# A change to a kernel

A Trainium2 kernel in raw Bass. Each change is traced through the code before it is run; then its result is given, and at the end why.

## The inputs

From the reference program:

~~~python
kernel_name = 'mk_flamingo_gated_d1_seqx_r8_a2ba96'
~~~

The reference program's inputs, by name, type and shape:

~~~text
x: float32 [4, 256, 256]
ctx_1024: float32 [4, 256, 128]
fside_BxSx2_0: float32 [4, 256, 2]
g_xattn: float32 [1]
g_ffn: float32 [1]
L0_xattn_Wq: float32 [256, 256]
L0_xattn_Wkv: float32 [128, 512]
L0_xattn_Wout: float32 [256, 256]
L0_xattn_bout: float32 [256]
L0_ffn_sw1: float32 [2, 256, 176]
L0_ffn_sb1: float32 [2, 176]
L0_ffn_sw2: float32 [2, 176, 256]
L0_ffn_sb2: float32 [2, 256]
L0_ffn_rw1: float32 [32, 256, 176]
L0_ffn_rb1: float32 [32, 176]
L0_ffn_rw2: float32 [32, 176, 256]
L0_ffn_rb2: float32 [32, 256]
L0_ffn_router_w: float32 [256, 32]
L0_ffn_router_b: float32 [32]
~~~

## The kernel

This version passes the check below. Parts that the changes do not touch are left out, as marked.

~~~python
from contextlib import ExitStack
import numpy as np
import concourse.bass as bass
from concourse import mybir
ALU = mybir.AluOpType
ACT = mybir.ActivationFunctionType
AX = mybir.AxisListType
F32 = mybir.dt.float32
F32R = mybir.dt.float32r
BF16 = mybir.dt.bfloat16
U32 = mybir.dt.uint32
I32 = mybir.dt.int32
# ... lines 13 to 18 left out
):
# ... lines 20 to 23 left out
    NT = B * N // P
# ... lines 25 to 38 left out
    TOPK = 6
# ... lines 40 to 43 left out
    X_ID, X_EXP, X_GATE = D, D + 1, D + 1 + TOPK
    ROW = D + 16
    NB = (TOK * TOPK + NE * (P - 1)) // P
# ... lines 47 to 52 left out
    with ExitStack() as keep:
        def sb(name, shape, dt=F32, where=keep):
            return where.enter_context(nc.sbuf_tensor(name, shape, dt))
        def sem(name):
            return keep.enter_context(nc.semaphore(name))
# ... lines 58 to 90 left out
        dif, ex = (sb(n, [P, NT, TOPK]) for n in ("dif", "ex"))
# ... lines 92 to 100 left out
        slot = sb("slot", [P, NT, TOPK], U32)
# ... lines 102 to 111 left out
        probs = [sa(f"probs{i}", [P, TB, GH, N]) for i in range(2)]
        oT = [sa(f"oT{i}", [P, N]) for i in range(2)]
        rden = [sa(f"rden{i}", [P, TB, 2, GH]) for i in range(2)]
        wq_sb = sa("wq_sb", [P, KD, D])
        wkv_sb = sa("wkv_sb", [P, 2 * D])
        ctx_sb = sa("ctx_sb", [P, NT, C])
        pos_sb = sa("pos_sb", [P, NT, 2])
        ang = sa("ang", [P, 2, NT * 4])
        turns = sa("turns", [P, 2, NT * 4])
        trig = sa("trig", [P, 2, NT, 4])
        cos8 = sa("cos8", [P, NT, 4, 2])
        sin8 = sa("sin8", [P, NT, 4, 2])
        xn = sa("xn", [P, B, TB, D])
        xnT = sa("xnT", [P, B, TB, KD, P])
        ctxT = sa("ctxT", [P, NT, P])
        qk32 = [sa(f"qk32{i}", [P, 2, TB, D]) for i in range(2)]
        Vpairs = Vx[:, :, :, :].rearrange("p n (m s h) r -> p n m s h r", s=2, h=GH)
        attnT = [Vx[:, n].rearrange("p h r -> p (h r)")[:, 0:TB * D].rearrange("p (t k q) -> p t k q", t=TB, k=KD)
                 for n in (0, 3)]
        turned = [v[:, :, :, :].rearrange("p t h n -> p (t h n)").rearrange("p (n s t c) -> p n s t c", n=2, s=2, t=TB)
                  for v in probs]
        v_flat = Vx[:, :, :, :].rearrange("p n h r -> p (n h r)")
        XROW_AT, CHOSEN_AT = TB * D, 3 * H * HR + TB * D
        PLACED_AT = XROW_AT + NT * ROW
        xrow = v_flat[:, XROW_AT:PLACED_AT].rearrange("p (n c) -> p n c", c=ROW)
        placed = v_flat[:, PLACED_AT:PLACED_AT + TB * TOPK * NE].rearrange("p (t k e) -> p t k e", t=TB, k=TOPK)
        marks = v_flat[:, CHOSEN_AT:CHOSEN_AT + TB * TOPK * NE].bitcast(BF16).rearrange("p (i t k e) -> p i t k e", i=2, t=TB, k=TOPK)
        chosen = [marks[:, i] for i in range(2)]
        assert PLACED_AT + TB * TOPK * NE <= 3 * H * HR and CHOSEN_AT + TB * TOPK * NE <= 4 * H * HR
        xT32 = attn[:, :, :].rearrange("p (b t) d -> p b (t d)", t=TB).rearrange("p b (k n) -> p b k n", k=KD)
        counted = blank[:, 0:(TB + 1) * NE].rearrange("p (t e) -> p t e", e=NE)
        roundup = blank[:, P:P + NE]
        halfsum = placed[:, 0, :, :].rearrange("p k e -> p (k e)")[:, 0:TB * TOPK * NE // 4].bitcast(BF16).rearrange(
            "p (t k e) -> p t k e", t=TB, k=TOPK // 2)
        HS_AT = 6 * H * HR
        hs = [v_flat[:, at:at + NS * HID] for at in (HS_AT, HS_AT + NS * HID)]
        HST_AT = HS_AT + 2 * NS * HID
        hsT = [v_flat[:, at:at + SHT * P].rearrange("p (t n) -> p t n", n=P) for at in (HST_AT, HST_AT + SHT * P)]
        early.close()
        w2 = sb("w2", [P, NE, 2, D])
        assert w2.shape[1] * 2 * D == 2 * NT * H * HR
        sb("hole", [P, NT, H, HR])
        xs = [sb(f"xs{i}", [P, ROW]) for i in range(ROWS_AHEAD)]
        xT = [sb(f"xT{i}", [P, KD, P]) for i in range(3)]
        hb = [sb(f"hb{i}", [P, HID]) for i in range(2)]
        hT = [sb(f"hT{i}", [P, 2, P]) for i in range(2)]
        gate = [sb(f"gate{i}", [P, 1]) for i in range(2)]
        gated = [sb(f"gated{i}", [P, TOPK]) for i in range(2)]
        ob = [sb(f"ob{i}", [P, D]) for i in range(SUMS)]
        upto_j = sb("upto_j", [P, P])
        later = sb("later", [P, NBP], BF16)
        be_i = sb("be_i", [P, NBP], I32)
        be = sb("be", [P, NBP])
        is_be = sb("is_be", [NE, NBP])
        b1b = sb("b1b", [P, 2, NBP])
        sb("spare", [P, SPARE])
        w1 = sb("w1", [P, KD, NE * HID])
        acc = w1[:, :, :].rearrange("p k n -> p (k n)")[:, 0:SUMS * NT * D].rearrange("p (s t d) -> p s t d", s=SUMS, t=NT)
        xd = nc.dram_tensor("rows_by_block", [NB * P, ROW], F32, kind="Internal").ap()
        yd = [nc.dram_tensor(f"sum{i}", [TOK + P, D], F32, kind="Internal").ap() for i in range(SUMS)]
        res = x_sb
        psum = keep.enter_context(nc.psum_tensor("psum", [P, 8, BANK], F32))
        banks = [psum[:, i, :] for i in range(8)]
        x_ld = [sem(f"x_ld{b}") for b in range(B)]
        ctx_ld = [sem(f"ctx_ld{b}") for b in range(B)]
        pos_ld, wq_ld, wkv_ld, gate_ld, out_w_ld, ws_ld, w1_ld, w2_ld = (
            sem(n) for n in ("pos_ld", "wq_ld", "wkv_ld", "gate_ld", "out_w_ld", "ws_ld", "w1_ld", "w2_ld"))
        warm = sem("warm")
        turn_mul = sem("turn_mul")
        ident_ok, pads_ok, pool_step = sem("ident_ok"), sem("pads_ok"), sem("pool_step")
        v_pads_ok = sem("v_pads_ok")
        dve_step, act_step = sem("dve_step"), sem("act_step")
        consts_ok, var_ok, root_ok, rstd_ok = (sem(n) for n in ("consts_ok", "var_ok", "root_ok", "rstd_ok"))
        ang_ok, trig_ok, xn_ok, xT_mm, xT_ok, cT_mm, cT_ok = (
            sem(n) for n in ("ang_ok", "trig_ok", "xn_ok", "xT_mm", "xT_ok", "cT_mm", "cT_ok"))
        q_mm, kv_mm, rot_ok, qkv_read, hi_ok, lo_ok, v_ok = (
            sem(n) for n in ("q_mm", "kv_mm", "rot_ok", "qkv_read", "hi_ok", "lo_ok", "v_ok"))
        t_mm, t_ok, s_mm, s_max, mhi_ok, m_ok, t2_mm, q2_ok, st_mm, exp_ok, pv_mm, o_ok, ot_mm, rd_ok, norm_ok = (
            sem(n) for n in ("t_mm", "t_ok", "s_mm", "s_max", "mhi_ok", "m_ok", "t2_mm", "q2_ok",
                             "st_mm", "exp_ok", "pv_mm", "o_ok", "ot_mm", "rd_ok", "norm_ok"))
        aT_mm, aT_ok, pj_mm, xn2_ok, x2T_mm, x2T_ok, lg_mm, lg_ok, pj_ok, xb_ok = (
            sem(n) for n in ("aT_mm", "aT_ok", "pj_mm", "xn2_ok", "x2T_mm", "x2T_ok", "lg_mm", "lg_ok", "pj_ok", "xb_ok"))
        blank_ok, id_ok, ramps_ok, blank_st = (sem(n) for n in ("blank_ok", "id_ok", "ramps_ok", "blank_st"))
        dif_ok, ex_ok, mask_ok, masks_ok, rk_mm, row_ok, slot_ok, dealt = (
            sem(n) for n in ("dif_ok", "ex_ok", "mask_ok", "masks_ok", "rk_mm", "row_ok", "slot_ok", "dealt"))
        raw_ok, ch_ok = sem("raw_ok"), sem("ch_ok")
        nstep_ok, at8_ok, exp_row_ok, rk_ok, had_ok, upto_ok, placed_ok, pool_placed = (
            sem(n) for n in ("nstep_ok", "at8_ok", "exp_row_ok", "rk_ok", "had_ok", "upto_ok", "placed_ok", "pool_placed"))
        later_ok, be_mm, be_ok, isbe_ok, b1_mm, b1_ok = (
            sem(n) for n in ("later_ok", "be_mm", "be_ok", "isbe_ok", "b1_mm", "b1_ok"))
        gfh_ok, ones_ok, sh_mm, hs_ok, st2_mm, hsT_ok, so_mm, shared_ok = (
            sem(n) for n in ("gfh_ok", "ones_ok", "sh_mm", "hs_ok", "st2_mm", "hsT_ok", "so_mm", "shared_ok"))
        xs_ld = [sem(f"xs_ld{i}") for i in range(ROWS_AHEAD)]
        xb_mm, xbT_ok, hb_mm, hb_ok, hbT_mm, hT_ok, o_mm, gate_ok, ob_ok = (
            sem(n) for n in ("xb_mm", "xbT_ok", "hb_mm", "hb_ok", "hbT_mm", "hT_ok", "o_mm", "gate_ok", "ob_ok"))
        summed = [sem(f"summed{i}") for i in range(SUMS)]
        sum_ld = [[sem(f"sum_ld{i}_{b}") for b in range(B)] for i in range(SUMS)]
        sum_ok, stored = sem("sum_ok"), sem("stored")
        norm0_ok = sem("norm0_ok")
        A_CT, A_XT, A_Q, A_WARM = banks[0:2], banks[6:8], banks[0:2], banks[7]
        A_KV = [psum[:, 2:4, :], psum[:, 4:6, :]]
        S_BANK, ST_BANK, O_BANK, T_BANK, T2_BANK = banks[0:3], banks[3:5], banks[5], banks[6], banks[7]
        C_AT = [[T_BANK, T_BANK] for b in range(B - 1)] + [[S_BANK[0], T2_BANK]]
        C_PJ = [[T_BANK, T_BANK] for b in range(B - 1)] + [[S_BANK[0], S_BANK[1]]]
        C_XT, C_LG = [T_BANK] * (B - 1) + [T2_BANK], [T_BANK[:, 0:TB * NE]] * (B - 1) + [T2_BANK[:, 0:TB * NE]]
        C_RK = [v[:, 0:TB * NE] for v in (T_BANK, T_BANK, O_BANK, O_BANK[:, P:2 * P])]
        C_UP = [v[:, TB * NE:(TB + 1) * NE] for v in (T_BANK, T_BANK, O_BANK, O_BANK[:, P:2 * P])]
        C_BE = O_BANK[:, 0:NBP]
        C_B1 = [O_BANK[:, N + c * P:N + c * P + NBP] for c in range(2)]
        assert (TB + 1) * NE <= P and B * NE == P
        SH_BANK, SHT_BANK = banks[2:4], [banks[4], banks[1]]
        SO_BANK = [banks[6][:, 0:D], banks[0][:, 0:D]]
        XT_BANK, H_BANK, HT_BANK, Y_BANK = [banks[6], banks[3]], [banks[0], banks[7]], banks[1:3], banks[4:6]
        ATTN_STEPS = [NG * (b + 1) + 5 for b in range(B - 1)]
        EARLY = B - 2
        PROJ_AT = [14, 23, 30]
        PROJ_STEPS = {14: (0, 0), 15: (0, 1), 23: (1, 0), 24: (1, 1), 30: (2, 0)}
        ROWS_AT = [18, 27]
        ROWS_STEPS = {v: b for b, v in enumerate(ROWS_AT)}
        SCORE_STEPS = {v + 1: b for b, v in enumerate(ROWS_AT)}
        COUNT_AT = [22, 31]
        COUNT_STEPS = {v: b for b, v in enumerate(COUNT_AT)}
        SB, STB = len(S_BANK), len(ST_BANK)
        OUT_BANK = T2_BANK[:, N:2 * N]
        LAST_ST = {GROUPS - 2: [ST_BANK[0], ST_BANK[1], S_BANK[0], S_BANK[1]],
                   GROUPS - 1: [S_BANK[2], ST_BANK[0], ST_BANK[1], S_BANK[0]]}
        def st_bank(g, n):
            return LAST_ST[g][n] if g in LAST_ST else ST_BANK[n % STB]
        xf = x.rearrange("b (t p) d -> p (b t) d", p=P)
        of = out.rearrange("b (t p) d -> p (b t) d", p=P)
        def rows_to_partitions(v, n):
            return v.partition_broadcast(n)
        block = keep.enter_context(nc.Block())
        @block.sync
        def _(sp):
            cf = ctx.rearrange("b (t p) c -> p (b t) c", p=P)
            def load_rows(b):
                sp.dma_start(x_sb[:, TB * b:TB * b + TB, :], xf[:, TB * b:TB * b + TB, :]).then_inc(x_ld[b], 16)
            def load_context(b):
                sp.dma_start(ctx_sb[:, TB * b:TB * b + TB, :], cf[:, TB * b:TB * b + TB, :]).then_inc(ctx_ld[b], 16)
            load_context(0)
            load_rows(0)
            sp.dma_start(wkv_sb[:, :], wkv).then_inc(wkv_ld, 16)
            load_context(1)
            load_rows(1)
            sp.dma_start(wq_sb[:, :, :], wq.rearrange("(k p) n -> p k n", p=P)).then_inc(wq_ld, 16)
            load_context(2)
            load_context(3)
            load_rows(2)
            load_rows(3)
            sp.dma_start(gx[:, :], rows_to_partitions(g_xattn, P)).then_inc(gate_ld, 16)
            sp.dma_start(gf[:, :], rows_to_partitions(g_ffn, P)).then_inc(gate_ld, 16)
            sp.dma_start(wout_sb[:, :, :], wout.rearrange("(k p) n -> p k n", p=P)).then_inc(out_w_ld, 16)
            sp.dma_start(rtw_sb[:, :, :], router_w.rearrange("(k p) n -> p k n", p=P)).then_inc(out_w_ld, 16)
            sp.dma_start(bout_sb[:, :], rows_to_partitions(bout, P)).then_inc(out_w_ld, 16)
            sp.dma_start(rtb_sb[:, :], rows_to_partitions(router_b, P)).then_inc(out_w_ld, 16)
            sp.dma_start(rb1_sb[:, :], rb1).then_inc(ws_ld, 16)
            for k in range(KD):
                sp.dma_start(w1s[:, k, :].rearrange("p (e h) -> p e h", h=HID),
                             sw1.rearrange("e (k p) h -> p k e h", p=P)[:, k]).then_inc(ws_ld, 16)
            sflat1 = sb1.rearrange("e h -> (e h)")
            for t in range(SHT):
                rows = P if t < SFULL else SREST
                sp.dma_start(b1s[0:rows, t:t + 1], sflat1[t * P:t * P + rows].rearrange("(p a) -> p a", a=1)).then_inc(ws_ld, 16)
            sflat2 = sw2.rearrange("e h n -> (e h) n")
            sp.dma_start(w2s[:, 0:SFULL, :], sflat2[0:SFULL * P, :].rearrange("(t p) n -> p t n", p=P)).then_inc(ws_ld, 16)
            sp.dma_start(w2s[0:SREST, SFULL, :], sflat2[SFULL * P:NS * HID, :]).then_inc(ws_ld, 16)
            sp.dma_start(w2s[SREST:SREST + NS, SFULL, :], sb2).then_inc(ws_ld, 16)
            sp.wait_ge(blank_ok, 1)
            sp.dma_start(xd.rearrange("(n p) c -> p n c", p=P),
                         blank[:, :].unsqueeze(1).to_broadcast([P, NB, ROW])).then_inc(blank_st, 16)
            for i in range(SUMS):
                sp.dma_start(yd[i].rearrange("(n p) c -> p n c", p=P),
                             blank[:, 0:D].unsqueeze(1).to_broadcast([P, NT + 1, D])).then_inc(blank_st, 16)
            sp.wait_ge(q_mm, B)
            sp.wait_ge(kv_mm, TB * B)
            sp.wait_ge(turn_mul, 2 * B)
            sp.wait_ge(qkv_read, B)
            sp.wait_ge(lo_ok, 2 * B)
            for k in range(KD):
                sp.dma_start(w1[:, k, :].rearrange("p (e h) -> p e h", h=HID),
                             rw1.rearrange("e (k p) h -> p k e h", p=P)[:, k]).then_inc(w1_ld, 16)
            def load_second(e0, e1):
                for c in range(2):
                    sp.dma_start(w2[0:HC, e0:e1, c, :],
                                 rw2[e0:e1, c * HC:(c + 1) * HC, :].rearrange("e p n -> p e n")).then_inc(w2_ld, 16)
            for b in range(B):
                sp.wait_ge(t_mm, NG * (b + 1))
                sp.wait_ge(t2_mm, NG * (b + 1))
                for first in (0, NE // 2):
                    load_second(first + b * NE // (2 * B), first + (b + 1) * NE // (2 * B))
            sp.dma_start(w2[HC:HC + 1, :, 1, :], rb2.rearrange("(a e) n -> a e n", a=1)).then_inc(w2_ld, 16)
            sp.wait_ge(dealt, 16 * NT * TOPK)
            for b in range(NB):
                r = b % ROWS_AHEAD
                if b >= ROWS_AHEAD:
                    sp.wait_ge(xb_mm, b - ROWS_AHEAD + 1)
                    sp.wait_ge(summed[b % SUMS], 16 * ((b - ROWS_AHEAD) // SUMS + 1))
                sp.dma_start(xs[r][:, :], xd[b * P:(b + 1) * P, :]).then_inc(xs_ld[r], 16)
            for n in range(SUMS):
                i = (NB + n) % SUMS
                sp.wait_ge(summed[i], 16 * len(range(i, NB, SUMS)))
                if n == 0:
                    sp.wait_ge(hb_mm, NB)
                for b in range(B):
                    sp.dma_start(acc[:, i, TB * b:TB * b + TB, :],
                                 yd[i][b * N:(b + 1) * N, :].rearrange("(t p) d -> p t d", p=P)).then_inc(sum_ld[i][b], 16)
            for b in range(B):
                sp.wait_ge(sum_ok, B * (SUMS - 1) + b + 1)
                sp.dma_start(of[:, TB * b:TB * b + TB, :], res[:, TB * b:TB * b + TB, :]).then_inc(stored, 16)
            sp.wait_ge(stored, 16 * B)
        @block.gpsimd
        def _(pool):
            steps = [0]
            WHOLE = float(1.5 * 2 ** 23)
            def then(ins):
                steps[0] += 1
                ins.then_inc(pool_step, 1)
                pool.wait_ge(pool_step, steps[0])
            then(pool.memset(ident[:, :], 0.0))
            pool.affine_select(out=ident[:, :], in_=ident[:, :], compare_op=ALU.not_equal, fill=1.0,
                               base=0, pattern=[[-1, P]], channel_multiplier=1).then_inc(ident_ok, 1)
            pool.wait_ge(ident_ok, 1)
            pool.tensor_copy(ident_r[:, :], ident[:, :]).then_inc(ident_ok, 1)
            pool.memset(Qx[:, :, :, R_MAX:HR].bitcast(F32), 0.0).then_inc(pads_ok, 1)
            then(pool.memset(halves[:, :], -0.5))
            def inverse_root(n, tiles):
                pool.wait_ge(var_ok, n)
                pool.tensor_tensor(rough[:, tiles], veps[:, tiles], halves[:, tiles], ALU.pow).then_inc(root_ok, 1)
            Vp = Vx[:, :, :, :].rearrange("p n (m s h) r -> p (n m) s h r", s=2, h=GH)
            pool.memset(Vp[:, :, 0, :, HD:HD + 1], 1.0)
            pool.memset(Vp[:, :, 0, :, HD + 1:HR], 0.0)
            inverse_root(1, slice(0, TB))
            inverse_root(2, slice(TB, 2 * TB))
            pool.memset(Vp[:, :, 1, :, 0:SLOT], 0.0)
            pool.memset(Vp[:, :, 1, :, SLOT + HD:SLOT + HD + 1], 1.0)
            pool.memset(Vp[:, :, 1, :, SLOT + HD + 1:HR], 0.0).then_inc(v_pads_ok, 1)
            inverse_root(3, slice(2 * TB, NT))
            then(pool.memset(blank[:, :], 0.0))
            pool.iota(blank[:, X_ID:X_ID + 1].bitcast(U32), pattern=[[0, 1]], base=TOK, channel_multiplier=1).then_inc(blank_ok, 1)
            for b in range(B):
                pool.wait_ge(hi_ok, 2 * b + 1)
                rows = slice(TB * b, TB * b + TB)
                q32, k32 = (qk32[b % 2][:, n].rearrange("p t (h d) -> p t h d", d=HD) for n in range(2))
                pool.tensor_tensor(Kx[:, rows, :, 2 * HD:3 * HD], k32, Kx[:, rows, :, 0:HD], ALU.subtract).then_inc(lo_ok, 1)
                pool.wait_ge(hi_ok, 2 * b + 2)
                pool.tensor_tensor(Qx[:, rows, :, HD:2 * HD], q32, Qx[:, rows, :, 0:HD], ALU.subtract).then_inc(lo_ok, 1)
            def residual_with_bias(n):
                if n == 0:
                    pool.wait_ge(act_step, 2)
                    pool.wait_ge(out_w_ld, 64)
                    then(pool.tensor_scalar(bout_sb[:, :], bout_sb[:, :], gx[:, 0:1], None, ALU.mult))
                    pool.wait_ge(xn_ok, NT)
                pool.tensor_tensor(x_sb[:, n, :], x_sb[:, n, :], bout_sb[:, :], ALU.add).then_inc(xb_ok, 1)
            def maxima(g):
                b, n = g // NG, g % NG
                dst = Qx[:, TB * b:TB * b + TB, GH * n:GH * n + GH, :]
                pool.wait_ge(s_max, 4 * g + 4)
                pool.tensor_copy(dst[:, :, :, R_MAX], nmax[g % 2][:, :, :]).then_inc(mhi_ok, 1)
                pool.wait_ge(mhi_ok, g + 1)
                pool.tensor_tensor(dst[:, :, :, R_MAX + 1], nmax[g % 2][:, :, :], dst[:, :, :, R_MAX],
                                   ALU.subtract).then_inc(m_ok, 1)
            def constants(part):
                if part == 0:
                    pool.memset(every[:, :], 1.0)
                    then(pool.memset(before_[:, :], 1.0))
                    pool.affine_select(out=before_[:, :], in_=before_[:, :], compare_op=ALU.is_ge, fill=0.0,
                                       base=-1, pattern=[[1, P]], channel_multiplier=-1).then_inc(ramps_ok, 1)
                if part == 1:
                    pool.wait_ge(pv_mm, NG)
                    pool.iota(xrow[:, 0:2 * TB, X_ID].bitcast(U32), pattern=[[P, 2 * TB]], base=0, channel_multiplier=1).then_inc(id_ok, 1)
                    pool.iota(ramp_e[:, :], pattern=[[1, NE]], base=0, channel_multiplier=0, allow_small_or_imprecise_dtypes=True)
                if part == 2:
                    pool.iota(ramp_b[:, :], pattern=[[1, NBP]], base=0, channel_multiplier=0, allow_small_or_imprecise_dtypes=True)
                    pool.iota(ramp_p[:, :], pattern=[[0, 1]], base=0, channel_multiplier=1,
                              allow_small_or_imprecise_dtypes=True).then_inc(ramps_ok, 1)
                if part == 3:
                    pool.wait_ge(pv_mm, 2 * NG)
                    pool.iota(xrow[:, 2 * TB:NT, X_ID].bitcast(U32), pattern=[[P, NT - 2 * TB]], base=2 * TB * P,
                              channel_multiplier=1).then_inc(id_ok, 1)
            def scales(b):
                tiles = slice(TB * b, TB * b + TB)
                inverse_root(b + 4, tiles)
                pool.wait_ge(root_ok, b + 4)
                then(pool.tensor_tensor(newton[:, tiles], rough[:, tiles], rough[:, tiles], ALU.mult))
                then(pool.tensor_tensor(newton[:, tiles], newton[:, tiles], veps[:, tiles], ALU.mult))
                then(pool.tensor_tensor(newton[:, tiles], newton[:, tiles], halves[:, tiles], ALU.mult))
                then(pool.tensor_tensor(newton[:, tiles], newton[:, tiles], consts[:, 3, 0:TB], ALU.add))
                pool.tensor_tensor(rstd[:, tiles], rough[:, tiles], newton[:, tiles], ALU.mult).then_inc(nstep_ok, 1)
                pool.wait_ge(nstep_ok, b + 1)
            def row_early(n):
                pool.wait_ge(pv_mm, NG)
                pool.tensor_scalar(xrow[:, n, 0:D], x_sb[:, n, :], mv[:, n, 0:1], rstd[:, n:n + 1],
                                   ALU.subtract, ALU.mult).then_inc(xn2_ok, 1)
            def mask_early(b):
                rows = slice(TB * b, TB * b + TB)
                c = chosen[b]
                some = halfsum[:, :, :, :]
                pool.wait_ge(ch_ok, b + 1)
                then(pool.tensor_tensor(some, c[:, :, 0:TOPK // 2, :], c[:, :, TOPK // 2:TOPK, :], ALU.add))
                then(pool.tensor_tensor(mask[:, rows, :], some[:, :, 0, :], some[:, :, 1, :], ALU.add))
                pool.tensor_tensor(mask[:, rows, :], mask[:, rows, :], some[:, :, 2, :], ALU.add).then_inc(mask_ok, 1)
            def marks_of(b):
                rows = slice(TB * b, TB * b + TB)
                pool.wait_ge(at8_ok, b + 1)
                pool.tensor_tensor(dif[:, rows, :], top8[:, rows, 0:TOPK],
                                   top8[:, rows, 0].unsqueeze(2).to_broadcast([P, TB, TOPK]), ALU.subtract).then_inc(dif_ok, 1)
                pool.tensor_copy(xrow[:, rows, X_EXP:X_EXP + TOPK], at8[:, rows, 0:TOPK]).then_inc(exp_row_ok, 1)
            def blocks_needed(b):
                pool.wait_ge(rk_ok, b + 1)
                then(pool.tensor_scalar(roundup, counted[:, TB, :], 1.0 / P, (P - 1) / (2 * P), ALU.mult, ALU.add))
                then(pool.tensor_scalar(roundup, roundup, WHOLE, None, ALU.add))
                pool.tensor_scalar(blocks[:, b, :], roundup, WHOLE, None, ALU.subtract).then_inc(had_ok, 1)
                pool.wait_ge(had_ok, 1)
            def places_early(b):
                pool.wait_ge(upto_ok, 1)
                then(pool.tensor_tensor(new_off[:, b, :], upto[:, b, :], blocks[:, b, :], ALU.subtract))
                then(pool.tensor_scalar(new_off[:, B - 1, :], new_off[:, b, :], float(P), None, ALU.mult))
                then(pool.tensor_tensor(place[:, :, :], counted[:, 0:TB, :],
                                        new_off[:, B - 1, :].unsqueeze(1).to_broadcast([P, TB, NE]), ALU.add))
                pool.tensor_tensor(placed[:, :, :, :], chosen[b][:, :, :, :],
                                   place[:, :, :].unsqueeze(2).to_broadcast([P, TB, TOPK, NE]), ALU.mult).then_inc(placed_ok, 1)
                then(pool.tensor_tensor(masks[:, b, :], mask[:, 0, :], mask[:, 1, :], ALU.add))
                then(pool.tensor_copy(old_off[:, b + 1, :], new_off[:, b, :]))
                pool.tensor_scalar(rows_full[:, b, :], blocks[:, b, :], float(P), None, ALU.mult).then_inc(masks_ok, 1)
                pool.wait_ge(masks_ok, 1)
            def deal(first, last):
                for j in range(first, last):
                    n, k = j // TOPK, j % TOPK
                    b = n // TB
                    if k == 0 and n % TB == 0:
                        pool.wait_ge(blank_st, 16 * (SUMS + 1))
                        pool.wait_ge(id_ok, 1 + b // 2)
                        pool.wait_ge(xn2_ok, TB * (b + 1))
                        pool.wait_ge(row_ok, b + 1)
                        pool.wait_ge(slot_ok, b + 1)
                    pool.indirect_dma_start(xd, bass.IndirectOffsetOnAxis(ap=slot[:, n, k:k + 1], axis=0),
                                            xrow[:, n, :], None).then_inc(dealt, 16)
            EACH = TB * TOPK
            DEALT_AT = {27: (0, 2), 28: (2, 4), 29: (4, 6), 30: (6, 7), 31: (7, 9)}
            SCALES_AT = [16, 25]
            for g in range(GROUPS):
                maxima(g)
                if g < NT:
                    residual_with_bias(g)
                if 10 <= g < 13:
                    constants(g - 10)
                if g == 20:
                    constants(3)
                for b in range(EARLY):
                    if g == SCALES_AT[b]:
                        scales(b)
                    if g == SCALES_AT[b] + 1:
                        row_early(TB * b)
                        row_early(TB * b + 1)
                    if g == ROWS_AT[b] + 2:
                        marks_of(b)
                    if g == ROWS_AT[b] + 3:
                        mask_early(b)
                if g == COUNT_AT[0] + 1:
                    blocks_needed(0)
                if g == COUNT_AT[0] + 2:
                    places_early(0)
                if g in DEALT_AT:
                    deal(*DEALT_AT[g])
            deal(DEALT_AT[31][1], EACH + 2)
            inverse_root(EARLY + 4, slice(TB * EARLY, TB * EARLY + TB))
            deal(EACH + 2, EACH + 4)
            pool.wait_ge(pv_mm, GROUPS)
            pool.wait_ge(root_ok, EARLY + 4)
            for i in range(2):
                pool.memset(hT[i][HC - HC % 32:P, 1, :], 1.0).then_inc(ones_ok, 1)
                pool.wait_ge(ones_ok, 2 * i + 1)
                pool.memset(hsT[i][SREST:P, SFULL, :], 1.0).then_inc(ones_ok, 1)
                pool.wait_ge(ones_ok, 2 * i + 2)
            deal(EACH + 4, EACH + 10)
            inverse_root(B + 3, slice(NT - TB, NT))
            deal(EACH + 10, NT * TOPK)
            for b in range(NB):
                i = b % SUMS
                pool.wait_ge(ob_ok, b + 1)
                if b >= SUMS:
                    pool.wait_ge(summed[i], 16 * (b // SUMS))
                pool.indirect_dma_start(yd[i], bass.IndirectOffsetOnAxis(ap=xs[b % ROWS_AHEAD][:, X_ID:X_ID + 1].bitcast(U32), axis=0),
                                        ob[i][:, :], None, compute_op=ALU.add).then_inc(summed[i], 16)
        @block.scalar
        def _(act):
            act.dma_start(pos_sb[:, :, :], pos.rearrange("b (t p) a -> p (b t) a", p=P)).then_inc(pos_ld, 16)
            def context(b):
                act.wait_ge(cT_mm, b + 1)
                act.activation(ctxT[:, TB * b:TB * b + TB, :],
                               A_CT[b % 2][:, (b // 2) * TB * P:(b // 2 + 1) * TB * P].rearrange("p (t q) -> p t q", q=P),
                               ACT.Copy).then_inc(cT_ok, 1)
            def normalise_rows(b, dst, done):
                for t in range(TB):
                    n = TB * b + t
                    act.activation(dst[:, t, :], x_sb[:, n, :], ACT.Identity, bias=shift[:, n:n + 1],
                                   scale=rstd[:, n:n + 1]).then_inc(done, 1)
            def evacuate(b):
                act.wait_ge(xT_mm, b + 1)
                act.activation(xnT[:, b], A_XT[b % 2].rearrange("p (t k q) -> p t k q", t=TB, k=KD), ACT.Copy).then_inc(xT_ok, 1)
            context(0)
            context(1)
            act.wait_ge(ang_ok, 1)
            act.activation(trig[:, :, :, :], ang[:, :, :].rearrange("p s (t f) -> p s t f", f=4), ACT.Sin).then_inc(trig_ok, 1)
            def read_values(b):
                act.wait_ge(kv_mm, TB * (b + 1))
                for second in range(2):
                    act.activation(Vpairs[:, TB * b:TB * b + TB, :, second, :, SLOT * second:SLOT * second + HD],
                                   A_KV[b % 2][:, :, D:2 * D].rearrange("p t (m s h d) -> p t m s h d", s=2, h=GH, d=HD)[:, :, :, second],
                                   ACT.Copy).then_inc(v_ok, 1)
            def evacuate_t(i):
                act.wait_ge(t_mm, i + 1)
                act.activation(QK[i % RING][:, :, :], T_BANK[:, :].rearrange("p (a n) -> p a n", a=2), ACT.Copy).then_inc(t_ok, 1)
            def high_parts(b):
                rows = slice(TB * b, TB * b + TB)
                q32, k32 = (qk32[b % 2][:, n].rearrange("p t (h d) -> p t h d", d=HD) for n in range(2))
                act.wait_ge(rot_ok, 2 * b + 1)
                act.activation(Kx[:, rows, :, 0:HD], k32, ACT.Copy).then_inc(hi_ok, 1)
                act.activation(Kx[:, rows, :, HD:2 * HD], k32, ACT.Copy)
                act.wait_ge(rot_ok, 2 * b + 2)
                act.activation(Qx[:, rows, :, 0:HD], q32, ACT.Copy).then_inc(hi_ok, 1)
# ... lines 534 to 695 left out
        def _(dve):
# ... lines 697 to 845 left out
            def normalised_rows(b):
                normalise_rows(b, xrow[:, TB * b:TB * b + TB, 0:D], xn2_ok)
# ... lines 848 to 865 left out
            def choice_of(b):
                rows = slice(TB * b, TB * b + TB)
                return dve.tensor_tensor(chosen[b % 2][:, :, :, :], ramp_e[:, :].unsqueeze(1).unsqueeze(1).to_broadcast([P, TB, TOPK, NE]),
                                         xrow[:, rows, X_EXP:X_EXP + TOPK].unsqueeze(3).to_broadcast([P, TB, TOPK, NE]), ALU.is_equal)
# ... lines 870 to 873 left out
            def gate_sums(b):
# ... lines 875 to 878 left out
                dve.scalar_tensor_tensor(out=xrow[:, rows, X_GATE:X_GATE + TOPK], in0=ex[:, rows, :], scalar=gf[:, 0:1],
                                         in1=red[:, 1, rows].unsqueeze(2).to_broadcast([P, TB, TOPK]),
# ... lines 881 to 935 left out
            def choose(b):
# ... lines 937 to 939 left out
                dve.tensor_tensor(dif[:, rows, :], top8[:, rows, 0:TOPK],
                                  top8[:, rows, 0].unsqueeze(2).to_broadcast([P, TB, TOPK]), ALU.subtract).then_inc(dif_ok, 1)
                then(dve.tensor_copy(xrow[:, rows, X_EXP:X_EXP + TOPK], at8[:, rows, 0:TOPK]))
                then(choice_of(b))
                mask_of(b)
            def places(b):
# ... lines 946 to 966 left out
                then(dve.tensor_tensor(placed[:, :, :, :], chosen[b % 2][:, :, :, :],
                                       place[:, :, :].unsqueeze(2).to_broadcast([P, TB, TOPK, NE]), ALU.mult))
# ... lines 969 to 992 left out
            def shared_sum(n):
                dve.wait_ge(so_mm, n + 1)
                dve.scalar_tensor_tensor(out=x_sb[:, n, :], in0=SO_BANK[n % 2], scalar=gfh[:, 0:1], in1=x_sb[:, n, :],
                                         op0=ALU.mult, op1=ALU.add).then_inc(shared_ok, 1)
# ... lines 997 to 1034 left out
            def block_gate(b):
# ... lines 1036 to 1039 left out
                dve.scalar_tensor_tensor(out=gated[b % 2][:, :], in0=xs[r][:, X_EXP:X_EXP + TOPK], scalar=be[:, b:b + 1],
                                         in1=xs[r][:, X_GATE:X_GATE + TOPK], op0=ALU.is_equal, op1=ALU.mult,
# ... lines 1042 to 1056 left out
            for n in range(SUMS):
                i = (NB + n) % SUMS
                for b in range(B):
# ... lines 1060 to 1063 left out
                    else:
                        dve.wait_ge(shared_ok, NT)
                    dve.tensor_tensor(res[:, rows, :], x_sb[:, rows, :], acc[:, i, rows, :], ALU.add).then_inc(sum_ok, 1)
        @block.tensor
        def _(pe):
# ... lines 1069 to 1257 left out
            def second_rows_transposed(b):
# ... lines 1259 to 1263 left out
                for t in range(TB):
                    for k in range(KD):
                        n = (t * KD + k) * P
                        ins = pe.transpose(C_XT[b][:, n:n + P], xrow[:, TB * b + t, k * P:(k + 1) * P], ident[:, :])
# ... lines 1268 to 1325 left out
                    output_projection(*PROJ_STEPS[i])
                if i in ROWS_STEPS:
                    second_rows_transposed(ROWS_STEPS[i])
                if i in SCORE_STEPS:
                    router_scores(SCORE_STEPS[i])
                if i in COUNT_STEPS:
                    counts(COUNT_STEPS[i])
            pairs(shifted_score(GROUPS - 3, 2), shifted_score(GROUPS - 3, 3))
            outputs(PAIRS - 3)
            transposed_with_max(GROUPS - 1)
            pe.wait_ge(s_max, 4 * GROUPS)
            pairs(*(shifted_score(GROUPS - 2, n) for n in range(GH)))
            pe.wait_ge(rk_ok, EARLY)
            output_projection(B - 2, TB - 1)
            values(GROUPS - 3)
            pairs(*(shifted_score(GROUPS - 1, n) for n in range(GH)))
            values(GROUPS - 2)
            outputs(PAIRS - 2)
            values(GROUPS - 1)
            def shared_hidden(n):
                if n == 0:
                    pe.wait_ge(ws_ld, 16 * (KD + SHT + 4))
                    pe.wait_ge(exp_ok, 4 * GROUPS)
                if n >= 2:
                    pe.wait_ge(hs_ok, n - 1)
                for k in range(KD):
                    ins = pe.matmul(SH_BANK[n % 2][:, 0:NS * HID], xT32[:, n // TB, k, (n % TB) * P:(n % TB + 1) * P], w1s[:, k, :],
                                    start=(k == 0), stop=(k == KD - 1))
                ins.then_inc(sh_mm, 1)
            def shared_transposed(n):
                pe.wait_ge(hs_ok, n + 1)
                if n == 1:
                    pe.wait_ge(pj_ok, TB * B)
                if n >= 2:
                    pe.wait_ge(hsT_ok, n - 1)
                for t in range(SHT):
                    rows = P if t < SFULL else SREST
                    ins = pe.transpose(SHT_BANK[n % 2][0:rows, t * P:(t + 1) * P], hs[n % 2][:, t * P:t * P + rows], ident[:, :])
                ins.then_inc(st2_mm, 1)
            def shared_out(n):
                pe.wait_ge(hsT_ok, n + 1)
                if n == 0:
                    pe.wait_ge(lg_ok, B - 1)
                if n >= 2:
                    pe.wait_ge(shared_ok, n - 1)
                for t in range(SHT):
                    rows = P if t < SFULL else SREST + NS
                    ins = pe.matmul(SO_BANK[n % 2], hsT[n % 2][0:rows, t, :], w2s[0:rows, t, :], start=(t == 0), stop=(t == SHT - 1))
                ins.then_inc(so_mm, 1)
            shared_hidden(0)
            outputs(PAIRS - 1)
            second_rows_transposed(B - 2)
            shared_hidden(1)
            router_scores(B - 2)
            pe.wait_ge(pj_ok, TB * (B - 1))
            pe.wait_ge(norm0_ok, 1)
            attention_tile_transposed(B - 1, 0).then_inc(aT_mm, 1)
            pe.wait_ge(norm_ok, PAIRS)
            attention_tile_transposed(B - 1, 1).then_inc(aT_mm, 1)
            shared_transposed(0)
            for t in range(TB):
                output_projection(B - 1, t)
            counts(B - 2)
            shared_out(0)
            shared_transposed(1)
            shared_hidden(2)
            shared_out(1)
            shared_transposed(2)
            shared_hidden(3)
            second_rows_transposed(B - 1)
            shared_transposed(3)
            router_scores(B - 1)
            shared_out(2)
            shared_hidden(4)
            counts(B - 1)
            shared_transposed(4)
            shared_out(3)
            shared_hidden(5)
            shared_transposed(5)
            shared_out(4)
# ... lines 1406 to 1411 stand in the diff
            for c in range(2):
                ins = pe.matmul(C_B1[c][0:HC, :], rb1_sb[:, c * HC:(c + 1) * HC], is_be[:, :], start=True, stop=True)
            ins.then_inc(b1_mm, 1)
            shared_hidden(7)
            shared_transposed(7)
            shared_out(6)
            shared_out(7)
            assert NT == 8
            expert = {}
            def block_transposed(b):
                r = b % ROWS_AHEAD
                pe.wait_ge(xs_ld[r], 16 * (b // ROWS_AHEAD + 1))
                if b >= 2:
                    pe.wait_ge(xbT_ok, b - 1)
                for k in range(KD):
                    ins = pe.transpose(XT_BANK[b % 2][:, k * P:(k + 1) * P], xs[r][:, k * P:(k + 1) * P], ident[:, :])
                ins.then_inc(xb_mm, 1)
# ... lines 1429 to 1434 stand in the diff
                    ins = pe.matmul(H_BANK[b % 2][:, 0:HID], xT[b % 3][:, k, :], w1[:, k, bass.ds(expert[b] * HID, HID)],
                                    start=(k == 0), stop=(k == KD - 1))
                ins.then_inc(hb_mm, 1)
            def block_hidden_transposed(b):
                pe.wait_ge(hb_ok, b + 1)
                if b >= 2:
                    pe.wait_ge(hT_ok, b - 1)
                for c in range(2):
                    ins = pe.transpose(HT_BANK[b % 2][0:HC, c * P:(c + 1) * P], hb[b % 2][:, c * HC:(c + 1) * HC], ident[:, :])
                ins.then_inc(hbT_mm, 1)
            def block_second(b):
                pe.wait_ge(hT_ok, b + 1)
                if b >= 2:
                    pe.wait_ge(ob_ok, b - 1)
                for c in range(2):
                    rows = HC + c
                    ins = pe.matmul(Y_BANK[b % 2][:, 0:D], hT[b % 2][0:rows, c, :],
# ... lines 1452 to 1458 stand in the diff
            pe.wait_ge(ones_ok, 4)
            pe.wait_ge(w1_ld, 16 * KD)
            pe.wait_ge(w2_ld, 16 * (4 * B + 1))
            for b in range(-3, NB):
                if b + 3 < NB:
                    block_transposed(b + 3)
                if 0 <= b + 2 < NB:
                    block_first(b + 2)
                if 0 <= b + 1 < NB:
                    block_hidden_transposed(b + 1)
                if b >= 0:
                    block_second(b)
_INS = ['x', 'ctx_1024', 'fside_BxSx2_0', 'g_xattn', 'g_ffn', 'L0_xattn_Wq', 'L0_xattn_Wkv', 'L0_xattn_Wout',
        'L0_xattn_bout', 'L0_ffn_sw1', 'L0_ffn_sb1', 'L0_ffn_sw2', 'L0_ffn_sb2', 'L0_ffn_rw1', 'L0_ffn_rb1',
        'L0_ffn_rw2', 'L0_ffn_rb2', 'L0_ffn_router_w', 'L0_ffn_router_b']
_OUTS = [((4, 256, 256), 'float32')]
def kernel(**inputs):
    import numpy as _np
    import concourse.bacc as _bacc
    from concourse import mybir as _mybir
    from concourse.bass_utils import run_bass_kernel_spmd as _run
    nc = _bacc.Bacc("TRN2", target_bir_lowering=False, num_devices=1)
    arrays, args = {}, []
    for name in _INS:
        a = _np.ascontiguousarray(inputs[name])
        arrays[f"in_{name}_dram"] = a
        args.append(nc.dram_tensor(f"in_{name}_dram", a.shape, _mybir.dt.from_np(a.dtype), kind="ExternalInput").ap())
    for i, (shape, dtype) in enumerate(_OUTS):
        dt = _mybir.dt.from_np(_np.dtype(dtype))
        args.append(nc.dram_tensor(f"out_{i}_dram", shape, dt, kind="ExternalOutput").ap())
    gated_cross_attention_moe(nc, *args)
    r = _run(nc, [arrays], core_ids=[0])
    got = tuple(r.results[0][f"out_{i}_dram"] for i in range(len(_OUTS)))
    return got[0]
~~~

## The check

Each version is built for the chip and then run in the instruction-level simulator with its race detector on. The run must end, and the outputs must be finite and agree with the reference within bounds. A version can fail by a data race, a semaphore race, a deadlock, NaN or inf, wrong values, a read of memory that it has not written, or a refusal by the build. The simulator fills memory that was never written with NaN and refuses most reads of bytes that still belong to an earlier tile. The race detector takes semaphore waits and drains, with what follows from them, as order. Queue order serves between TensorE's matmuls and transposes, except in the row-tile case below; on another engine it does not order a compute instruction's write after an earlier compute instruction's read, whatever the distance. It also counts as data races, when nothing orders them, two engines on one PSUM bank and 32-partition quadrant, reads included; two matmuls from different row tiles of one tiling mode into one bank and quadrant; and two Pool instructions in which different Q7 cores both read or both write the same 16 partitions, the cores being counted from each operand's start partition. A wait on an engine's compute instruction covers its earlier compute instructions. Most reads of SBUF or PSUM bytes last written under another tensor's name are refused, padding included.

## Change 1, to the kernel above

~~~diff
--- before.py
+++ after.py
@@ -1406,6 +1406,7 @@
             shared_hidden(6)
             pe.wait_ge(later_ok, 1)
             pe.matmul(C_BE, every[:, :], later[:, :], start=True, stop=True).then_inc(be_mm, 1)
+            pe.wait_ge(dealt, 16 * (NT * TOPK - 8))
             shared_transposed(6)
             shared_out(5)
             pe.wait_ge(isbe_ok, 1)
@@ -1429,6 +1430,8 @@
             def block_first(b):
                 expert[b] = pe.value_load(be_i[0:1, b:b + 1], min_val=0, max_val=NE - 1)
                 pe.wait_ge(xbT_ok, b + 1)
+                if b == 0:
+                    pe.wait_ge(shared_ok, NT)
                 if b >= 2:
                     pe.wait_ge(hb_ok, b - 1)
                 for k in range(KD):
@@ -1452,7 +1455,7 @@
                                     w2[0:rows, bass.ds(expert[b], 1), c, :].rearrange("p a n -> p (a n)"),
                                     start=(c == 0), stop=(c == 1))
                 ins.then_inc(o_mm, 1)
-            pe.wait_ge(shared_ok, NT)
+            pe.wait_ge(shared_ok, NT - 1)
             pe.wait_ge(slot_ok, B)
             pe.wait_ge(b1_ok, 1)
             pe.wait_ge(be_ok, 1)
~~~

### Trace

1. The hunks.
   - Hunk 1 adds `pe.wait_ge(dealt, 16 * (NT * TOPK - 8))` on TensorE, between the `C_BE` matmul and `shared_transposed(6)`.
   - Hunk 2 adds `pe.wait_ge(shared_ok, NT)` inside `block_first`, for b == 0 only.
   - Hunk 3 lowers the wait before the block loop from `shared_ok` >= NT to NT - 1. Banks 6 and 0 are concerned, through `SO_BANK`, `XT_BANK` and `H_BANK`.

2. Numbers for hunk 1. `assert NT == 8` and `TOPK = 6` give 48 row DMAs. Each one does `.then_inc(dealt, 16)`, so the total is 768. The new threshold is 16 * 40 = 640, which is short of the total. The old reader of this semaphore, `sp.wait_ge(dealt, 16 * NT * TOPK)`, asks for all 768.

3. Which DMAs can be in flight around 640? TB = 2, so EACH = 12, and the last call is `deal(22, 48)`. Inside `deal`, the waits stand under `if k == 0 and n % TB == 0`. That holds at j = 0, 12, 24 and 36.
   - At j = 24, Pool waits for `slot_ok` >= 3 and the others, then issues 24 to 35 with no wait.
   - At j = 36, it waits for `slot_ok` >= 4, `row_ok` >= 4, `xn2_ok` >= 8 and `id_ok` >= 2, then issues 36 to 47 back to back.
   - No wait in `deal` names `dealt`, so nothing holds DMA 40 until DMA 39 has completed.

4. Can different increments make up 640? The Trainium skill's page on DMA bandwidth and descriptors says that a DMA's 16 comes from up to 16 engines that finish independently. It adds that two DMAs in flight on one semaphore can fill each other's count. With DMAs 0 to 38 landed (624), DMA 39 at 10 and DMA 40 at 6, the sum is 640 while DMA 39 is incomplete. DMAs 41 to 47 can contribute too. One Pool queue does not repair this, since the same page gives no completion order for DMAs through one engine. The wait at 640 is therefore met by different sets of increments, which is a semaphore race.

5. Does any earlier wait on TensorE pin the state? Before the new line come `pe.wait_ge(later_ok, 1)` and the shared-expert waits. None of them names `dealt` or follows from DMA completion. Nor does Pool hold back issue for TensorE: its only gates before j = 40 to 47 are those of step 3. The race stays open.

6. Could hunk 1 deadlock first? Reaching 640 needs DMAs from j = 36 on, hence `slot_ok` 4. That rests on `counts(B - 1)`, which TensorE issues before `shared_hidden(5)`, ahead of the new wait. `be_mm` also comes before it. A cycle would need VectorE to wait for `so_mm` >= 6 (from `shared_out(5)`) before producing the last slots. The VectorE order that places `shared_sum` against `places` is left out, so this stays a possibility without evidence.

7. Numbers for hunks 2 and 3. Is bank 6 safe at `shared_ok` >= 7? `SO_BANK[n % 2]` puts n = 6 in bank 6 and n = 7 in bank 0. The first loop trip, b = -3, runs only `block_transposed(0)`, which writes `XT_BANK[0]` = bank 6. The seventh `shared_ok` increment is `shared_sum(6)`, the last reader of bank 6, so the lowered wait covers it.

8. Is bank 0 written before `shared_sum(7)` has read it? Trip b = -2 runs `block_transposed(1)` into bank 3, then `block_first(0)` into `H_BANK[0]` = bank 0. Bank 3 last held `shared_hidden(7)`, and `shared_transposed(7)` waits `hs_ok` >= 8 before the loop. For bank 0, the new `pe.wait_ge(shared_ok, NT)` stands before the k loop of `block_first(0)`. The read is ordered.

9. Later trips. At b = -1, `block_first(1)` writes bank 7 and `block_hidden_transposed(0)` writes bank 1, both behind the full wait. At b = 0, `block_second(0)` writes bank 4, last used by `shared_transposed(6)` and read before `hsT_ok` 7, which `shared_out(6)` waited for. A middle trip such as b = 10 repeats the banks under `xbT_ok`, `hb_ok`, `hT_ok` and `ob_ok`. The last, b = NB - 1, runs only `block_second`. Waiting for `shared_ok` 8 blocks nothing, since `shared_out(7)` is issued earlier.

10. Weighing. The bank handover of hunks 2 and 3 closes. The partial-count wait on `dealt` stays open on the printed lines, because up to twelve DMAs are issued unordered around its threshold. A deadlock through the unseen VectorE order ranks second, lacking any printed support. The forecast is a semaphore race on `dealt`, reported at the TensorE wait for 640.

Verdict before the run: it fails with a semaphore race (chance of passing: 7 in 100).

### Result

The version failed with a semaphore race.

~~~text
SemaphoreRace: PE (I-5899) waits for semaphore $178 dealt >= 640, which can be met by Pool (I-602) (incremented it to 16), Pool (I-605) (incremented it to 32), Pool (I-612) (incremented it to 48), Pool (I-615) (incremented it to 64), Pool (I-625) (incremented it to 80), Pool (I-628) (incremented it to 96), Pool (I-641) (incremented it to 112), Pool (I-648) (incremented it to 128), Pool (I-651) (incremented it to 144), Pool (I-654) (incremented it to 160), Pool (I-657) (incremented it to 176), Pool (I-660) (incremented it to 192), Pool (I-668) (incremented it to 208), Pool (I-671) (incremented it to 224), Pool (I-676) (incremented it to 240), Pool (I-679) (incremented it to 256), Pool (I-692) (incremented it to 272), Pool (I-695) (incremented it to 288), Pool (I-698) (incremented it to 304), Pool (I-701) (incremented it to 320), Pool (I-704) (incremented it to 336), Pool (I-707) (incremen
~~~

## Trying a fix

Step 4 found this fault: the message's PE wait, I-5899 on `dealt` >= 640, is hunk 1's line. The Pool increments it lists, before it is cut, are the row DMAs. A repair must count all 48 DMAs, 768, since no smaller count has a fixed set.

~~~diff
--- before.py
+++ after.py
@@ -1407,5 +1407,5 @@
             pe.wait_ge(later_ok, 1)
             pe.matmul(C_BE, every[:, :], later[:, :], start=True, stop=True).then_inc(be_mm, 1)
-            pe.wait_ge(dealt, 16 * (NT * TOPK - 8))
+            pe.wait_ge(dealt, 16 * NT * TOPK)
             shared_transposed(6)
             shared_out(5)
~~~

At 768 every increment is needed, so no other set can meet the wait; the SP wait already uses that total. The new risk is a deadlock, but 640 also needed DMAs from j = 36 on, and the last twelve are issued without a wait between them, so 768 needs no further gate. VectorE and ScalarE order is partly left out, which leaves some doubt. Hunks 2 and 3 keep their bank handover. Chance of passing: 86 in 100.

The patched version passed the check.

The pass confirms that the full count closes the race and ends without deadlock in the simulator; the patched version was not run on a chip. It cures the ambiguous wait. It gives up the margin of eight DMAs: TensorE now waits for all of them. The cause's "A repair must count all 48 DMAs" is too strong, since a separate semaphore for some DMAs could also fix the set. Hunks 2 and 3 were not tested alone.

## Why change 1 failed

For DMA increments like these, none of which the waiting engine already knows to have landed, a wait for at least a count is safe against an increment that it did not count only when that increment is ordered after the wait, or after the increments that the wait counted. The `deal` DMAs on `dealt` are ordered in neither way. Before the change, the only printed wait was `16 * NT * TOPK`, the full total, which leaves no increment out.

On a chip the count could be met early. In the printed code TensorE reads nothing those DMAs write behind this wait, SP's loads of `xd` still wait for 768, and the original kernel has no such TensorE wait. No wrong data would follow, so only the checker objects (not run on a chip).

The trace in hindsight. The forecast was right, by the right cause. Step 4 decided it, with step 3's finding that no wait in `deal` names `dealt`. Step 10 is false in "up to twelve DMAs are issued unordered around its threshold": the waits at j = 0, 12, 24 and 36 cover no completion of a `deal` DMA (`blank_st` covers the earlier blank stores), so all 48 are unordered. Step 5 is too broad in two places: `shared_hidden(0)` waits for the weight loads through `ws_ld`, and Pool also passes `pool.wait_ge(pv_mm, GROUPS)` before the last `deal` calls. Neither wait covers the completion of a `deal` DMA, so its conclusion holds. The deadlock doubt of step 6 rested on left-out VectorE lines. Its "A cycle would need VectorE to wait for `so_mm` >= 6" is too narrow: a wait for `st2_mm` >= 7, which `shared_transposed(6)` raises behind the new wait, could close a cycle too. The patched version waits for all 48 DMAs at the same place and ends, which settles that for it. It also keeps the bank handover of steps 7 to 9 and passes, so those closings stand in the simulator.

To carry over. When a change adds a wait for part of a semaphore's total, check whether each increment that the count leaves out is ordered after the wait or after the increments that it counts. If one is ordered after neither, the partial count does not tell which DMAs have landed, even when all are issued on one queue.
